# Software-pipelined q/k part splitting and reordered stack and shift moves in the attention, edge-filter and MoE kernel

A Trainium2 kernel in raw Bass, reviewed for correctness before it was run.

## The reference

~~~python
import numpy as np
import jax
import jax.numpy as jnp
def _softmax(x, axis=-1):
    return jax.nn.softmax(x, axis=axis)
def _gelu(x):
    return jax.nn.gelu(x, approximate=True)
def _silu(x):
    return jax.nn.silu(x)
def _sigmoid(x):
    return jax.nn.sigmoid(x)
def _layernorm(x, axis=-1, eps=1e-05):
    m = jnp.mean(x, axis=axis, keepdims=True)
    v = jnp.var(x, axis=axis, keepdims=True)
    return (x - m) / jnp.sqrt(v + eps)
def _scatter_add(tgt, idx, src, axis=0):
    return tgt.at[idx].add(src)
def _segment_sum(src, seg, n):
    return jax.ops.segment_sum(src, seg, n)
kernel_name = 'mk_early_fusion_embed_d1_tok_img1024_r4_f1084b'
def setup_inputs(seed: int=0):
    np.random.seed(seed)
    _w = jnp.asarray
    def _rec_inputs():
        import jax
        import jax.numpy as jnp
        _rk = jax.random.key(seed)
        x = jax.random.uniform(jax.random.fold_in(_rk, 1), (8, 3, 256, 256), jnp.float32, 0.0, 1)
        x_txt = jax.random.randint(jax.random.fold_in(_rk, 51), (8, 128), 0, 31999, jnp.int32)
        return (x, x_txt)
    x, x_txt = _rec_inputs()
    def _L0_tok_setup():
        import jax, jax.numpy as jnp
        import numpy as np
        _GRAY_W = (0.2989, 0.587, 0.114)
        key = jax.random.key(seed)
        x = jax.random.uniform(key, (32, 3, 256, 256), dtype=jnp.float32)
        sx = jnp.array([[-3.0, 0.0, 3.0], [-10.0, 0.0, 10.0], [-3.0, 0.0, 3.0]], dtype=jnp.float32)
        scharr = jnp.stack([sx, sx.T])[:, None, :, :]
        return {'x': x, 'scharr': scharr}
    _L0_tok_all = _L0_tok_setup()
    _L0_tok_in = {k: v for k, v in _L0_tok_all.items() if k in ('scharr',)}
    del _L0_tok_all
    def _L0_txt_setup():
        import jax, jax.numpy as jnp
        import numpy as np
        VOCAB = 8000
        EMBED = 256
        RANK = 16
        ALPHA = 16
        SCALING = ALPHA / RANK
        key = jax.random.key(seed)
        k_x, k_w, k_a = jax.random.split(key, 3)
        x = jax.random.randint(k_x, (4, 1024), 0, VOCAB, dtype=jnp.int32)
        base_weight = jax.random.normal(k_w, (EMBED, VOCAB), dtype=jnp.float32) * 0.02
        lora_A = jax.random.normal(k_a, (VOCAB, RANK), dtype=jnp.float32) * 0.02
        lora_B = jnp.zeros((RANK, EMBED), dtype=jnp.float32)
        return {'x': x, 'base_weight': base_weight, 'lora_A': lora_A, 'lora_B': lora_B}
    _L0_txt_all = _L0_txt_setup()
    _L0_txt_in = {k: v for k, v in _L0_txt_all.items() if k in ('base_weight', 'lora_A', 'lora_B')}
    del _L0_txt_all
    def _L0_attn_setup():
        import jax, jax.numpy as jnp
        import numpy as np
        DIM_EMB = 256
        NUM_HEADS = 16
        DIM_HEAD = DIM_EMB // NUM_HEADS
        key = jax.random.key(seed)
        k1, k2, k3 = jax.random.split(key, 3)
        x = jax.random.normal(k1, (4, 512, DIM_EMB), dtype=jnp.float32)
        w_qkv = jax.random.normal(k2, (3 * NUM_HEADS * DIM_HEAD, DIM_EMB), dtype=jnp.float32) * DIM_EMB ** (-0.5)
        w_out = jax.random.normal(k3, (DIM_EMB, NUM_HEADS * DIM_HEAD), dtype=jnp.float32) * (NUM_HEADS * DIM_HEAD) ** (-0.5)
        return {'x': x, 'w_qkv': w_qkv, 'w_out': w_out}
    _L0_attn_all = _L0_attn_setup()
    _L0_attn_in = {k: v for k, v in _L0_attn_all.items() if k in ('w_qkv', 'w_out')}
    del _L0_attn_all
    def _L0_ffn_setup():
        import jax, jax.numpy as jnp
        import numpy as np
        B, S, D, E, F, K = (4, 256, 256, 8, 704, 1)
        key = jax.random.key(seed)
        ks = jax.random.split(key, 8)
        sc = 0.02
        return {'x_bsD': jax.random.normal(ks[0], (B, S, D), jnp.float32), 'router_DE': jax.random.normal(ks[1], (D, E), jnp.float32) * sc, 'w1_eDF': jax.random.normal(ks[2], (E, D, F), jnp.float32) * sc, 'w3_eDF': jax.random.normal(ks[3], (E, D, F), jnp.float32) * sc, 'w2_eFD': jax.random.normal(ks[4], (E, F, D), jnp.float32) * sc, 'ws1_DF': jax.random.normal(ks[5], (D, F), jnp.float32) * sc, 'ws3_DF': jax.random.normal(ks[6], (D, F), jnp.float32) * sc, 'ws2_FD': jax.random.normal(ks[7], (F, D), jnp.float32) * sc}
    _L0_ffn_all = _L0_ffn_setup()
    _L0_ffn_in = {k: v for k, v in _L0_ffn_all.items() if k in ('router_DE', 'w1_eDF', 'w3_eDF', 'w2_eFD', 'ws1_DF', 'ws3_DF', 'ws2_FD')}
    del _L0_ffn_all
    return {'x': x, 'x_txt': x_txt, 'L0_tok_scharr': _L0_tok_in['scharr'], 'L0_txt_base_weight': _L0_txt_in['base_weight'], 'L0_txt_lora_A': _L0_txt_in['lora_A'], 'L0_txt_lora_B': _L0_txt_in['lora_B'], 'L0_attn_w_qkv': _L0_attn_in['w_qkv'], 'L0_attn_w_out': _L0_attn_in['w_out'], 'L0_ffn_router_DE': _L0_ffn_in['router_DE'], 'L0_ffn_w1_eDF': _L0_ffn_in['w1_eDF'], 'L0_ffn_w3_eDF': _L0_ffn_in['w3_eDF'], 'L0_ffn_w2_eFD': _L0_ffn_in['w2_eFD'], 'L0_ffn_ws1_DF': _L0_ffn_in['ws1_DF'], 'L0_ffn_ws3_DF': _L0_ffn_in['ws3_DF'], 'L0_ffn_ws2_FD': _L0_ffn_in['ws2_FD']}
def reference(x, x_txt, L0_tok_scharr, L0_txt_base_weight, L0_txt_lora_A, L0_txt_lora_B, L0_attn_w_qkv, L0_attn_w_out, L0_ffn_router_DE, L0_ffn_w1_eDF, L0_ffn_w3_eDF, L0_ffn_w2_eFD, L0_ffn_ws1_DF, L0_ffn_ws3_DF, L0_ffn_ws2_FD):
    import jax
    import jax.numpy as jnp
    def _L0_tok_ref(x, scharr):
        import jax, jax.numpy as jnp
        import numpy as np
        _GRAY_W = (0.2989, 0.587, 0.114)
        w = jnp.asarray(_GRAY_W, dtype=x.dtype)
        gray = jnp.einsum('bchw,c->bhw', x, w)[:, None]
        edges = jax.lax.conv_general_dilated(gray, scharr, window_strides=(1, 1), padding='SAME', dimension_numbers=('NCHW', 'OIHW', 'NCHW'))
        abs_edges = jnp.sqrt(jnp.square(edges))
        edge = abs_edges.sum(axis=1) / 2
        return edge
    def _L0_txt_ref(x, base_weight, lora_A, lora_B):
        import jax, jax.numpy as jnp
        import numpy as np
        VOCAB = 8000
        EMBED = 256
        RANK = 16
        ALPHA = 16
        SCALING = ALPHA / RANK
        x_emb = base_weight.T[x]
        lora = jnp.einsum('bsr,re->bse', lora_A[x], lora_B)
        return x_emb + lora * SCALING
    def _L0_attn_ref(x, w_qkv, w_out):
        import jax, jax.numpy as jnp
        import numpy as np
        DIM_EMB = 256
        NUM_HEADS = 16
        DIM_HEAD = DIM_EMB // NUM_HEADS
        b, t, _ = x.shape
        scale = DIM_HEAD ** (-0.5)
        qkv = jnp.einsum('bte,fe->btf', x, w_qkv)
        qkv = qkv.reshape(b, t, 3, NUM_HEADS, DIM_HEAD)
        q, k, v = (qkv[:, :, 0], qkv[:, :, 1], qkv[:, :, 2])
        scores = jnp.einsum('bihd,bjhd->bhij', q, k) * scale
        weights = jax.nn.softmax(scores, axis=-1)
        attn = jnp.einsum('bhij,bjhd->bhid', weights, v)
        concat = attn.transpose(0, 2, 1, 3).reshape(b, t, NUM_HEADS * DIM_HEAD)
        return jnp.einsum('btf,ef->bte', concat, w_out)
    def _L0_ffn_ref(x_bsD, router_DE, w1_eDF, w3_eDF, w2_eFD, ws1_DF, ws3_DF, ws2_FD):
        import jax, jax.numpy as jnp
        import numpy as np
        B, S, D, E, F, K = (4, 256, 256, 8, 704, 1)
        b, s, d = x_bsD.shape
        a = b * s
        x_aD = x_bsD.reshape(a, d)
        scores_aE = x_aD @ router_DE
        vals_aK, idx_aK = jax.lax.top_k(scores_aE, K)
        masked_aE = jnp.full_like(scores_aE, -jnp.inf).at[jnp.arange(a)[:, None], idx_aK].set(vals_aK)
        gates_Ea = jax.nn.sigmoid(masked_aE).T
        routed_in_EaD = jax.lax.stop_gradient(gates_Ea[:, :, None] * x_aD[None, :, :])
        mid_EaF = jax.nn.silu(jnp.einsum('ead,edf->eaf', routed_in_EaD, w1_eDF)) * jnp.einsum('ead,edf->eaf', routed_in_EaD, w3_eDF)
        routed_out_EaD = jnp.einsum('eaf,efd->ead', mid_EaF, w2_eFD)
        shared_aD = jax.nn.silu(x_aD @ ws1_DF) * (x_aD @ ws3_DF) @ ws2_FD
        out_aD = shared_aD + routed_out_EaD.sum(axis=0)
        return out_aD.reshape(b, s, d)
    h = _L0_tok_ref(x, L0_tok_scharr)
    h = jnp.concatenate([h, _L0_txt_ref(x_txt, L0_txt_base_weight, L0_txt_lora_A, L0_txt_lora_B)], axis=1)
    h = h + _L0_attn_ref(_layernorm(h, axis=-1), L0_attn_w_qkv, L0_attn_w_out)
    h = h + _L0_ffn_ref(_layernorm(h, axis=-1), L0_ffn_router_DE, L0_ffn_w1_eDF, L0_ffn_w3_eDF, L0_ffn_w2_eFD, L0_ffn_ws1_DF, L0_ffn_ws3_DF, L0_ffn_ws2_FD)
    return h
_drawn_inputs = setup_inputs
def setup_inputs(seed=0):
    import zlib
    import numpy as np
    out = dict(_drawn_inputs(seed))
    spreads = {'L0_txt_lora_B': (0.0, 0.1)}
    factors = {'L0_ffn_router_DE': 8.0,
     'L0_ffn_w1_eDF': 8.0,
     'L0_ffn_w3_eDF': 8.0,
     'L0_ffn_w2_eFD': 8.0,
     'L0_ffn_ws1_DF': 4.722,
     'L0_ffn_ws3_DF': 4.672,
     'L0_ffn_ws2_FD': 4.692}
    for name, (base, spread) in spreads.items():
        noise = np.random.default_rng([zlib.crc32(name.encode()), seed]).standard_normal(out[name].shape)
        drawn = base * np.exp(spread * noise) if base else spread * noise
        out[name] = jnp.asarray(drawn.astype(out[name].dtype))
    for name, factor in factors.items():
        out[name] = (out[name] * factor).astype(out[name].dtype)
    return out
~~~

## The kernel before

This version passed the check below.

Parts that the change does not touch are left out, as marked.

~~~python
from contextlib import ExitStack
import concourse.bass as bass
from concourse import mybir
ALU = mybir.AluOpType
ACT = mybir.ActivationFunctionType
AX = mybir.AxisListType
F32 = mybir.dt.float32
F32R = mybir.dt.float32r
BF16 = mybir.dt.bfloat16
I32 = mybir.dt.int32
P = 128
EPS = 1e-5
GRAY = (0.2989, 0.587, 0.114)
USES = [
    (0, "attn_back", 3, -1), (0, "shift", 1, 0),
    (1, "xT", 0, 1), (1, "xT", 1, 1),
    (2, "attnT", 0, -1), (2, "attnT", 1, -1),
    (3, "qk", 0, 1), (4, "qk", 2, 1), (4, "proj", 0, -1), (5, "qk", 1, 1), (5, "proj", 1, -1),
    (6, "qk", 3, 1), (6, "shift", 2, 0), (6, "proj", 2, -1),
    (8, "attn_back", 0, 0),
    (9, "x2T", 0, -1), (9, "x2T", 1, -1),
    (10, "router", 0, -1),
# ... lines 23 to 35 left out
BANK = {(what, n): i % 3 for i, (_, what, n, _) in enumerate(USES)}
PROLOGUE = [("loraT", 0), ("loraT", 1), ("lora", 0), ("lora", 1), ("lora", 2), ("lora", 3),
# ... lines 38 to 41 left out
PLACE = {("qk", 0): 0, ("qk", 2): 1, ("qk", 1): 2, ("qk", 3): 3}
HALVES = 24
class Signal:
    def __init__(self, sem, per, by=1):
        self.sem, self.per, self.by = sem, per, by
    def at(self, batch, n=None):
        return (batch * self.per + (self.per if n is None else n + 1)) * self.by
def embed_block_moe_kernel(nc, x, x_txt, scharr, base_rows, lora_A, lora_B, w_qkvT, w_outT, router,
                           w1, w3, w2, ws1, ws3, ws2, out):
    NB, C, IMG, D = x.shape
    TXT = x_txt.shape[1]
    TOK = IMG + TXT
    NT = TOK // P
    HEADS = 16
    DH = D // HEADS
    VOCAB, RANK = lora_A.shape
    E, _, F = w1.shape
    NF = (F + P - 1) // P
    FT = [min(P, F - P * f) for f in range(NF)]
    DC = D // P
    G = 4
    NG = HEADS // G
    NTOK = NB * TOK
    COLS = NB * NT
    TILES = NTOK // P + E - 1
    HF = F // 2
    PARTS = [(0, 0), (0, 1), (0, 2), (1, 0), (1, 1), (2, 0)]
    KROWS = len(PARTS) * DH
    assert TILES % 2 == 1 and NT == 3 and DC == 2 and DH == 16 and KROWS + 3 <= P and HF <= 512 and HF % 2 == 0
    parts_dram = nc.dram_tensor("parts_dram", [3, 4, P, TOK], BF16).ap()
    shift_dram = nc.dram_tensor("shift_dram", [3, HEADS, TOK], BF16).ap()
    gated_dram = nc.dram_tensor("gated_dram", [NB, TOK, D], F32).ap()
    ctx = ExitStack()
    with ctx:
        def sb(name, shape, dt, scope=ctx):
            return scope.enter_context(nc.sbuf_tensor(name, shape, dt))
        def ps(name, shape, dt):
            return ctx.enter_context(nc.psum_tensor(name, shape, dt))
        def signal(name, per, by=1):
            return Signal(ctx.enter_context(nc.semaphore(name)), per, by)
        def sem(name):
            return ctx.enter_context(nc.semaphore(name))
# ... lines 84 to 124 left out
        xn = sb("xn", [P, NT, D], F32)
        xn2 = sb("xn2", [P, NT, D], F32)
        xT = [sb(f"xT_{s}", [P, DC, TOK], F32R) for s in ("high", "low")]
        attnT = [sb(f"attnT_{s}", [P, DC, TOK], F32R) for s in ("high", "low")]
        x2T = attnT
        mid = [sb(f"mid_{s}", [P, NF, TOK], F32R) for s in ("high", "low")]
        mid_f = sb("mid_f", [P, 2, TOK], F32)
        tanh = sb("tanh", [P, 2, TOK], F32)
        half_u = sb("half_u", [P, TOK], F32)
        rest = sb("rest", [P, TOK], F32)
        attn = sb("attn", [P, NT, D], F32)
        ot = sb("ot", [P, TOK], F32)
        stats = sb("stats", [P, 2, NT, 6], F32)
        mv = sb("mv", [P, 2, NT, 2], F32)
        rstd = sb("rstd", [P, 2, NT], F32)
        smax = sb("smax", [P, NT, G], F32)
        smax_r = sb("smax_r", [P, NT, G], F32)
        shift_p = sb("shift_p", [P, NT, 3, G], BF16)
        shift_T = sb("shift_T", [3 * G, TOK], BF16)
# ... lines 144 to 151 left out
        wd = [sb(f"wd_{s}", [P, NF, D], F32R) for s in ("high", "low")]
        ids = sb("ids", [P, NB], I32)
        ids_n = sb("ids_n", [P, NB], I32)
        consts_made = sem("consts_made")
# ... lines 156 to 175 left out
        KINDS = {"attn_back": 4, "shift": 4, "xT": 2, "attnT": 2, "qk": 4, "proj": 3, "x2T": 2,
# ... lines 177 to 233 left out
        mid_row = xn[:, :, :].rearrange("p t d -> p (t d)")[:, 0:F]
        mid_e = mid_row.rearrange("p (i n) -> p i n", i=2)
        midT_e = xn2[:, :, :].rearrange("p t d -> p (t d)")
        t_room = tanh[:, :, :].rearrange("p i t -> p (i t)")
        rt_a = t_room[:, 0:COLS * E].rearrange("p (c e) -> p c e", c=COLS)
        rt_e24 = t_room[:, COLS * E:2 * COLS * E].rearrange("p (e c) -> p e c", e=E)
        rt_te = t_room[:, 2 * COLS * E:2 * COLS * E + TILES * E].rearrange("p (t e) -> p t e", t=TILES)
        rt_ee = t_room[:, 640:640 + E * E].rearrange("p (e c) -> p e c", e=E)
        rt_b = half_u[:, 0:P]
        rt_small = rest[:, 0:64]
        rt_i = rest[:, 64:128].bitcast(I32)
        onehot = rest[:, 128:128 + COLS * E // 2].bitcast(BF16).rearrange("p (c e) -> p c e", c=COLS)
        tile_hot = attn[:, :, :].rearrange("p t d -> p (t d)")[:, 0:COLS * TILES].rearrange("p (c t) -> p c t", c=COLS)
        tile_val = mid_f[:, :, :].rearrange("p i t -> p (i t)")[:, 0:COLS * TILES].bitcast(BF16)\
            .rearrange("p (c i t) -> p c i t", c=COLS, i=2)
        slot_hot = xn[:, :, :].rearrange("p t d -> p (t d)").bitcast(BF16).rearrange("p (c s) -> p c s", c=12)
        slot_i = sb("slot_i", [P, 4], I32)
        minus_half = sb("minus_half", [P, NT], F32)
        router_T = half_u[0:E, :]
        gated_rows = gated_dram.rearrange("b t d -> (b t) d")
        out_rows = out.rearrange("b t d -> (b t) d")
# ... lines 255 to 261 left out
        LOW_AT = {12 + f: f for f in range(NF)}
# ... lines 263 to 273 left out
        def wait_bank(pe, phase, j, what, n):
# ... lines 275 to 289 left out
            pe.wait_ge(taken[kind].sem, taken[kind].at(batch, PLACE.get((kind, m), m)))
        def bank(what, n):
            return work[:, BANK[what, n], :]
        def head_rows(g):
# ... lines 294 to 296 left out
        def _(sp):
# ... lines 298 to 303 left out
                             x[bass.ds(b, 1)].rearrange("a c (p r) w -> p (a c) (r w)", r=2)
                             ).then_inc(x_loaded.sem, 16)
            def load_halo(b):
                if isinstance(b, int) and b == 0:
                    sp.wait_ge(picture0_step, 3)
                else:
                    sp.wait_ge(product_added.sem, product_added.at(b - 1, 1))
                sp.dma_start(gray[1:P, 0, 1:D + 1], gray[0:P - 1, 2, 1:D + 1]).then_inc(halo_in.sem, 16)
                sp.dma_start(gray[0:P - 1, 3, 1:D + 1], gray[1:P, 1, 1:D + 1]).then_inc(halo_in.sem, 16)
            def write_parts(b):
                if not (isinstance(b, int) and b == 0):
                    for g in range(NG):
                        sp.wait_ge(stack_in[g].sem, stack_in[g].at(b - 1))
                for m in (0, 2, 1, 3):
                    sp.wait_ge(parts_made.sem, parts_made.at(b, PLACE["qk", m]))
                    sp.dma_start(parts_dram[:, m].rearrange("a p t -> p a t"), parts[:, :, m, :]
                                 ).then_inc(parts_out.sem, 16)
            def load_stack(b, g):
                sp.wait_ge(parts_out.sem, parts_out.at(b))
                sp.sem_inc(sp_passed, 1)
                if not (isinstance(b, int) and b == 0):
                    sp.wait_ge(st_made.sem, st_made.at(b - 1, 12 * g + 11))
                m, row = head_rows(g)
                for i, (pq, pk) in enumerate(PARTS):
                    for dst, part, tile in ((q_st, pq, m), (k_st, pk, 2 + m)):
                        sp.dma_start(dst[DH * i:DH * i + DH, G * g:G * g + G, :],
                                     parts_dram[part, tile, row:row + G * DH, :]
                                     .rearrange("(h d) t -> d h t", d=DH)).then_inc(stack_in[g].sem, 16)
            def move_shift(b, g):
                sp.wait_ge(taken["shift"].sem, taken["shift"].at(b, g))
                sp.dma_start(shift_dram[:, G * g:G * g + G, :], shift_T[:, :]).then_inc(shift_out.sem, 16)
                sp.wait_ge(shift_out.sem, shift_out.at(b, g))
                for a in range(3):
                    sp.dma_start(q_st[KROWS + a:KROWS + a + 1, G * g:G * g + G, :],
                                 shift_dram[a:a + 1, G * g:G * g + G, :]).then_inc(shift_in[g].sem, 16)
            def store_rows(dram, picture, text, b, done):
                pic = dram[bass.ds(b, 1), 0:IMG, :].rearrange("a (p r) d -> p (a r) d", r=2)
                sp.dma_start(pic, picture).then_inc(done.sem, 16)
                txt = dram[bass.ds(b, 1), IMG:TOK, :].rearrange("a p d -> p (a d)")
                sp.dma_start(txt, text).then_inc(done.sem, 16)
            def store_gated(b):
# ... lines 345 to 366 left out
            load_x(1)
            sp.wait_ge(w_split, 1)
            load_weight(2, raw[0][:, 0:DC * F].rearrange("p (c n) -> p c n", c=DC),
                        ws1.rearrange("(c p) n -> p c n", p=P))
            sp.wait_ge(w_split, 3)
            load_weight(3, raw[1][:, 0:DC * F].rearrange("p (c n) -> p c n", c=DC),
                        ws3.rearrange("(c p) n -> p c n", p=P))
            load_halo(1)
            load_x(2)
            write_parts(0)
            load_stack(0, 0)
            sp.wait_ge(w_split, 4)
            load_weight(4, raw[0][:, 0:(NF - 1) * D].rearrange("p (c n) -> p c n", c=NF - 1),
                        ws2[0:(NF - 1) * P, :].rearrange("(c p) n -> p c n", p=P))
            load_weight(4, raw[0][0:FT[-1], (NF - 1) * D:NF * D], ws2[(NF - 1) * P:F, :])
            for g in range(1, NG):
                load_stack(0, g)
            move_shift(0, 0)
            def body(j, front, back, conv, load, carry):
                f, b = j + 1, j - 1
                if carry:
                    load_stack(j, 3)
                move_shift(j, 1)
                if conv:
                    load_halo(j + 2)
                if load:
                    load_x(j + 3)
                if front:
                    write_parts(f)
                if front:
                    load_stack(f, 0)
                move_shift(j, 2)
                if back:
                    store_gated(b)
                if front:
                    load_stack(f, 1)
                move_shift(j, 3)
                if front:
                    load_stack(f, 2)
                    move_shift(f, 0)
                if back:
                    store_out(b)
            body(0, True, False, True, True, False)
            with sp.Fori(1, NB - 3) as j:
                body(j, True, True, True, True, True)
            body(NB - 3, True, True, True, False, True)
            body(NB - 2, True, True, False, False, True)
            body(NB - 1, False, True, False, False, True)
            def load_expert(e):
# ... lines 416 to 440 left out
        def _(pool):
# ... lines 442 to 458 left out
            def add_product(b, n):
                pool.wait_ge(product_made.sem, product_made.at(b - 1, n))
                if not (isinstance(b, int) and b == 1 and n == 0):
                    pool.wait_ge(product_added.sem, product_added.at(b - 1, n - 1))
                into = gray[:, 1:3, 1:D + 1] if n < 2 else edge[:, (n - 2) // 8]
                nc.gpsimd.tensor_tensor(into, into, product[:, n % 2], ALU.add).then_inc(product_added.sem, 1)
            def norm_scale(which, b):
                pool.wait_ge(ln_aggr[which].sem, ln_aggr[which].at(b))
                pool.sem_inc(pool_passed, 1)
                nc.gpsimd.tensor_scalar(rstd[:, which, :], mv[:, which, :, 1], EPS, None, ALU.add
                                        ).then_inc(ln_rstd[which].sem, 1)
                pool.wait_ge(ln_rstd[which].sem, ln_rstd[which].at(b, 0))
                nc.gpsimd.tensor_tensor(rstd[:, which, :], rstd[:, which, :], minus_half[:, :], ALU.pow
                                        ).then_inc(ln_rstd[which].sem, 1)
            def low_mid(b, f):
                n = FT[f]
                pool.wait_ge(mid_high.sem, mid_high.at(b, f))
                nc.gpsimd.tensor_tensor(mid[1][0:n, f, :], mid_f[0:n, f % 2, :], mid[0][0:n, f, :].bitcast(F32),
                                        ALU.subtract).then_inc(mid_low.sem, 1)
            def part3(b, m):
                n = PLACE["qk", m]
                pool.wait_ge(part2_made.sem, part2_made.at(b, n))
                nc.gpsimd.tensor_tensor(parts[:, 2, m, :], rest[:, :], parts[:, 1, m, :], ALU.subtract
                                        ).then_inc(parts_made.sem, 1)
            pool.wait_ge(ids_step, 3)
            for b in range(NB):
                nc.gpsimd.indirect_dma_start(lora_a[:, b, :], None, lora_A[:, :],
                                             bass.IndirectOffsetOnAxis(ids[:, b:b + 1], 0)).then_inc(lora_in, 16)
            for b in range(NB):
                nc.gpsimd.indirect_dma_start(h[:, NT * b + 2, :], None, base_rows[:, :],
                                             bass.IndirectOffsetOnAxis(ids[:, b:b + 1], 0)).then_inc(text_in, 16)
            const(nc.gpsimd.memset(v_sb, 1.0))
            pool.wait_ge(consts_made, made_n[0])
            const(nc.gpsimd.memset(k_st[KROWS:KROWS + 3], 1.0))
            pool.wait_ge(consts_made, made_n[0])
            assert made_n[0] == CORE_CONSTS
            norm_scale(0, 0)
            for n in range(2):
                add_product(1, n)
            for m in (0, 2, 1, 3):
                part3(0, m)
            for n in range(2, 18):
                add_product(1, n)
            const(nc.gpsimd.iota(iota_p[:, :], [[1, P]], base=0, channel_multiplier=0, allow_small_or_imprecise_dtypes=True))
            const(nc.gpsimd.iota(iota_t[:, :], [[1, TILES]], base=0, channel_multiplier=0, allow_small_or_imprecise_dtypes=True))
            const(nc.gpsimd.iota(iota_e[:, :], [[1, E]], base=-E, channel_multiplier=0, allow_small_or_imprecise_dtypes=True))
            const(nc.gpsimd.iota(iota_k[:, :], [[P, COLS]], base=0, channel_multiplier=0, allow_small_or_imprecise_dtypes=True))
            const(nc.gpsimd.memset(lower_e[:, :, :], 1.0))
            pool.wait_ge(consts_made, made_n[0])
            const(nc.gpsimd.affine_select(out=lower_e[:, :, :], in_=lower_e[:, :, :], compare_op=ALU.is_gt, fill=0.0,
                                          base=0, pattern=[[1, E], [-1, E]], channel_multiplier=0))
            const(nc.gpsimd.iota(token[:, :, 0:2], [[TOK, NB], [1, 2]], base=-NTOK, channel_multiplier=2))
            const(nc.gpsimd.iota(token[:, :, 2:3], [[TOK, NB]], base=IMG - NTOK, channel_multiplier=1))
            assert made_n[0] == CONSTS
            norm_scale(0, 1)
            def body(j, front, back, conv):
                b, c = j - 1, j + 2
                for q in range(HALVES):
                    if q == 0 and conv:
                        add_product(c, 0)
                        add_product(c, 1)
                    for at_q, what, n, _ in USES:
                        if at_q == q and what == "qk" and front:
                            part3(j + 1, n)
                    if q == 8 and back:
                        norm_scale(1, b)
                    if q in LOW_AT and back:
                        low_mid(b, LOW_AT[q])
                    if 4 <= q < 20 and conv:
                        add_product(c, q - 2)
                    if q == 21 and conv:
                        norm_scale(0, c)
            body(0, True, False, True)
            with pool.Fori(1, NB - 2) as j:
                body(j, True, True, True)
            body(NB - 2, True, True, False)
            body(NB - 1, False, True, False)
            norm_scale(1, NB - 1)
            for f in range(NF):
                low_mid(NB - 1, f)
            def gather(k, i):
                nc.gpsimd.indirect_dma_start(xg[:, i, :], None, gated_rows,
                                             bass.IndirectOffsetOnAxis(slot_i[:, i:i + 1], 0),
                                             bounds_check=NTOK - 1, oob_is_err=False).then_inc(row_in[i], 16)
            def pick_slots(k, i, n):
                nc.gpsimd.tensor_copy(slot_i[:, i:i + 1], slot_of[:, bass.ds(k, 1)]).then_inc(slot_picked, 1)
                pool.wait_ge(slot_picked, n)
                pool.sem_inc(pool_passed, 1)
            def scatter(k, i, n):
# ... lines 548 to 552 left out
                nc.gpsimd.indirect_dma_start(out_rows, bass.IndirectOffsetOnAxis(slot_i[:, 2 + i:3 + i], 0), y_e[:, i, :],
                                             None, bounds_check=NTOK - 1, oob_is_err=False, compute_op=ALU.add
                                             ).then_inc(row_out[i], 16)
            nc.gpsimd.memset(xg, 0.0).then_inc(row_cleared, 1)
            pool.wait_ge(row_cleared, 1)
            pool.wait_ge(routed, 1)
# ... lines 559 to 585 left out
        def _(act):
            def begin_gray(b):
                act.wait_ge(x_loaded.sem, x_loaded.at(b))
                if isinstance(b, int) and b == 1:
                    act.wait_ge(picture0_step, PICTURE0)
                nc.scalar.activation(gray[:, 1:3, 1:D + 1], x_in[:, 0], ACT.Copy, scale=GRAY[0]
                                     ).then_inc(gray_begun.sem, 1)
            def make_product(b, n):
                if not (isinstance(b, int) and b == 1 and n < 2):
                    act.wait_ge(product_added.sem, product_added.at(b - 1, n - 2))
# ... lines 596 to 599 left out
                else:
                    f, k = divmod(n - 2, 8)
                    nc.scalar.activation(product[:, n % 2], gray_rows(k + 1), ACT.Copy, scale=taps[:, f, k + 1:k + 2]
                                         ).then_inc(product_made.sem, 1)
            def first_taps(b):
                act.wait_ge(halo_in.sem, halo_in.at(b))
                act.wait_ge(edge_step.sem, edge_step.at(b - 1))
# ... lines 607 to 617 left out
            def copy_high(kind, n, b, dst):
                act.wait_ge(made[kind].sem, made[kind].at(b, n))
                nc.scalar.activation(dst[0][:, n, :], bank(kind, n)[:, 0:TOK], ACT.Copy).then_inc(high[kind].sem, 1)
            def copy_ot(j, g):
                act.wait_ge(pv_made.sem, pv_made.at(j, 3 * g + 2))
                if not (isinstance(j, int) and j == 0 and g == 0):
                    act.wait_ge(made["attn_back"].sem, made["attn_back"].at(j, g - 1))
                nc.scalar.activation(ot[:, :], pv_ps[:, 0:TOK], ACT.Copy).then_inc(ot_copied.sem, 1)
            def copy_shift(b, g):
                act.wait_ge(made["shift"].sem, made["shift"].at(b, g))
                if not (isinstance(b, int) and b == 0 and g == 0):
                    act.wait_ge(shift_out.sem, shift_out.at(b, g - 1))
                nc.scalar.activation(shift_T[:, :], bank("shift", g).bitcast(BF16)[0:3 * G, 0:TOK], ACT.Copy
                                     ).then_inc(taken["shift"].sem, 1)
            def part1(b, m):
                n = PLACE["qk", m]
                act.wait_ge(made["qk"].sem, made["qk"].at(b, n))
                if not (isinstance(b, int) and b == 0):
                    act.wait_ge(parts_out.sem, parts_out.at(b - 1))
                nc.scalar.activation(parts[:, 0, m, :], bank("qk", m)[:, 0:TOK], ACT.Copy).then_inc(high["qk"].sem, 1)
            def part2(b, m):
                n = PLACE["qk", m]
                act.wait_ge(taken["qk"].sem, taken["qk"].at(b, n))
                nc.scalar.activation(parts[:, 1, m, :], rest[:, :], ACT.Copy).then_inc(part2_made.sem, 1)
            def copy_v(b, t):
                act.wait_ge(made["v"].sem, made["v"].at(b, t))
                if not (isinstance(b, int) and b == 0):
                    act.wait_ge(pv_made.sem, pv_made.at(b - 1))
                nc.scalar.activation(v_sb[:, t, :, 0:DH], bank("v", t)[:, 0:D].rearrange("p (h d) -> p h d", h=HEADS),
                                     ACT.Copy).then_inc(taken["v"].sem, 1)
            def tanh_of(b, f):
                act.wait_ge(made["gate"].sem, made["gate"].at(b, f))
                act.wait_ge(taken["gate"].sem, taken["gate"].at(b, f - 2) if f >= 2 else taken["gate"].at(b - 1))
                n = FT[f]
                nc.scalar.activation(tanh[0:n, f % 2, :], bank("gate", f)[0:n, 0:TOK], ACT.Tanh, scale=0.5
                                     ).then_inc(tanh_made.sem, 1)
            def high_mid(b, f):
# ... lines 655 to 657 left out
                n = FT[f]
                nc.scalar.activation(mid[0][0:n, f, :], mid_f[0:n, f % 2, :], ACT.Copy).then_inc(mid_high.sem, 1)
            def gate_exponential(b):
                act.wait_ge(best_found.sem, best_found.at(b))
# ... lines 662 to 674 left out
            for m in (0, 2, 1, 3):
                part1(0, m)
                part2(0, m)
            first_taps(1)
            for n in range(2, 18):
                make_product(1, n)
            copy_shift(0, 0)
            act.wait_ge(consts_made, CORE_CONSTS)
            for t in range(NT):
                copy_v(0, t)
            act.wait_ge(w_split, SPLITS)
            def body(j, front, back, conv, end=False):
                f, b, c = j + 1, j - 1, j + 2
                for q in range(HALVES):
                    if not end:
                        exps(j, q // 2, q % 2)
                    if q in (6, 12, 18) and not end:
                        copy_ot(j, q // 6 - 1)
                    if q == 0 and conv:
                        begin_gray(c)
                        make_product(c, 0)
                        make_product(c, 1)
                    if q == 4 and conv:
                        first_taps(c)
                    if 4 <= q < 20 and conv:
                        make_product(c, q - 2)
                    for at_q, what, n, ahead in USES:
                        if at_q != q or not {1: front, 0: not end, -1: back}[ahead]:
                            continue
                        if what == "shift":
                            copy_shift(j + ahead, n)
                        elif what == "xT":
                            copy_high("xT", n, f, xT)
                        elif what == "attnT":
                            if n == 0 and not (isinstance(b, int) and b == 0):
                                act.wait_ge(made["up"].sem, made["up"].at(b - 1))
                            copy_high("attnT", n, b, attnT)
                        elif what == "x2T":
                            if n == 0:
                                act.wait_ge(made["proj"].sem, made["proj"].at(b))
                            copy_high("x2T", n, b, x2T)
                        elif what == "qk":
                            part1(f, n)
                            part2(f, n)
                        elif what == "router":
                            act.wait_ge(router_made.sem, router_made.at(b))
                            if not (isinstance(b, int) and b == 0):
                                act.wait_ge(taken["up"].sem, taken["up"].at(b - 1))
                            nc.scalar.activation(router_T, bank("router", 0)[0:E, 0:TOK], ACT.Copy
                                                 ).then_inc(router_copied.sem, 1)
                        elif what == "gate":
                            tanh_of(b, n)
                            if n == 0:
                                gate_exponential(b)
                            if n >= 1:
                                high_mid(b, n - 1)
                    if q == 17 and back:
                        high_mid(b, NF - 1)
                if not end:
                    copy_ot(j, 3)
                if front:
                    for t in range(NT):
                        copy_v(f, t)
            body(0, True, False, True)
            with act.Fori(1, NB - 2) as j:
                body(j, True, True, True)
            body(NB - 2, True, True, False)
            body(NB - 1, False, True, False)
            body(NB, False, True, False, end=True)
            def e_transposed(k):
                act.wait_ge(e_xT, k + 1)
                if not (isinstance(k, int) and k == 0):
                    act.wait_ge(e_up, k)
                nc.scalar.activation(xT_e, pv_ps[:, 0:D], ACT.Copy).then_inc(e_xT_copied, 1)
            def e_gate(k):
                act.wait_ge(e_gate_made, k + 1)
# ... lines 751 to 753 left out
            def e_mid_transposed(k):
                act.wait_ge(e_midT, k + 1)
                if not (isinstance(k, int) and k == 0):
                    act.wait_ge(e_down, k)
                nc.scalar.activation(midT_e[:, 0:4 * P], work[:, 0, :], ACT.Copy).then_inc(e_midT_a, 1)
            def e_result(k, i):
                act.wait_ge(e_down, k + 1)
                if not (isinstance(k, int) and k < 2):
                    act.wait_ge(row_out[i], (k - i) * 8)
                nc.scalar.activation(y_e[:, i, :], work[:, 2, 0:D], ACT.Copy).then_inc(e_y, 1)
            e_transposed(0)
            e_gate(0)
# ... lines 766 to 785 left out
        def _(dve):
            V = nc.vector
# ... lines 788 to 794 left out
            def split(dst, src, loaded, count):
# ... lines 796 to 798 left out
                dve.wait_ge(w_high, splits[0])
                V.tensor_tensor(dst[1], src, dst[0].bitcast(F32), ALU.subtract).then_inc(w_split, 1)
            def as3(room_, c):
                return room_.rearrange("p (c n) -> p c n", c=c)
            def edges(b):
# ... lines 804 to 811 left out
                V.tensor_tensor(h[:, bass.ds(b * NT, 2), :], edge[:, 0], edge[:, 1], ALU.add).then_inc(edge_step.sem, 1)
            def norm_stats(which, b, tiles=range(NT)):
                if not (isinstance(b, int) and b == 0):
                    dve.wait_ge(ln_done[which].sem, ln_done[which].at(b - 1))
                dve.sem_inc(dve_passed, 1)
                for t in tiles:
                    V.bn_stats(stats[:, which, t, :], h[:, bass.ds(b * NT + t, 1), :].rearrange("p a d -> p (a d)")
                               ).then_inc(ln_stats[which].sem, 1)
                if NT - 1 not in tiles:
                    return
                for t in range(NT):
# ... lines 823 to 825 left out
            def norm_apply(which, b, dst):
                dve.wait_ge(ln_rstd[which].sem, ln_rstd[which].at(b))
                for t in range(NT):
                    V.tensor_scalar(dst[:, t, :], h[:, bass.ds(b * NT + t, 1), :].rearrange("p a d -> p (a d)"),
                                    mv[:, which, t, 0:1], rstd[:, which, t:t + 1], ALU.subtract, ALU.mult
                                    ).then_inc(ln_done[which].sem, 1)
            def low_part(kind, n, b, dst):
                dve.wait_ge(high[kind].sem, high[kind].at(b, n))
                V.tensor_tensor(dst[1][:, n, :], bank(kind, n)[:, 0:TOK], dst[0][:, n, :].bitcast(F32), ALU.subtract
                                ).then_inc(taken[kind].sem, 1)
            def rest_of(b, m):
                n = PLACE["qk", m]
                dve.wait_ge(high["qk"].sem, high["qk"].at(b, n))
                if not (isinstance(b, int) and b == 0 and n == 0):
                    dve.wait_ge(parts_made.sem, parts_made.at(b, n - 1))
                V.tensor_tensor(rest[:, :], bank("qk", m)[:, 0:TOK], parts[:, 0, m, :], ALU.subtract
                                ).then_inc(taken["qk"].sem, 1)
            def maxima(b, g, i):
                hh, t = divmod(i, NT)
                n = 12 * g + i
                if i == 0 and not (isinstance(b, int) and b == 0 and g == 0):
                    dve.wait_ge(shift_split.sem, shift_split.at(b, g - 1))
                dve.wait_ge(smax_made.sem, smax_made.at(b, n))
                V.reduce_max(smax[:, t, hh:hh + 1], sm_ps[:, n % 2, 0:TOK], axis=AX.X).then_inc(smax_found.sem, 1)
            def split_shift(b, g):
                dve.wait_ge(smax_found.sem, smax_found.at(b, 12 * g + 11))
                if not (isinstance(b, int) and b == 0 and g == 0):
                    dve.wait_ge(made["shift"].sem, made["shift"].at(b, g - 1))
                V.tensor_scalar(shift_p[:, :, 0, :], smax[:, :, :], -1.0, None, ALU.mult).then_inc(shift_step.sem, 1)
                dve.wait_ge(shift_step.sem, shift_step.at(b, 3 * g))
                V.scalar_tensor_tensor(out=smax_r[:, :, :], in0=smax[:, :, :], scalar=-1.0, in1=shift_p[:, :, 0, :],
                                       op0=ALU.mult, op1=ALU.subtract).then_inc(shift_step.sem, 1)
                dve.wait_ge(shift_step.sem, shift_step.at(b, 3 * g + 1))
                V.tensor_copy(shift_p[:, :, 1, :], smax_r[:, :, :]).then_inc(shift_step.sem, 1)
# ... lines 860 to 872 left out
            def add_to_rows(kind, b, t):
                dve.wait_ge(made[kind].sem, made[kind].at(b, t))
                row = h[:, bass.ds(b * NT + t, 1), :].rearrange("p a d -> p (a d)")
                V.tensor_tensor(row, bank(kind, t)[:, 0:D], row, ALU.add).then_inc(taken[kind].sem, 1)
            def take_scores(b):
                dve.wait_ge(made["router"].sem, made["router"].at(b))
# ... lines 879 to 884 left out
            def gate_rows(b):
                dve.wait_ge(gate_exp.sem, gate_exp.at(b))
                V.tensor_scalar(gate[:, :], gate[:, :], 1.0, None, ALU.add).then_inc(gate_step.sem, 1)
                dve.wait_ge(gate_step.sem, gate_step.at(b, 0))
                V.reciprocal(gate[:, :], gate[:, :]).then_inc(gate_step.sem, 1)
# ... lines 890 to 893 left out
            def middle(b, f):
# ... lines 895 to 902 left out
                dve.wait_ge(made["up"].sem, made["up"].at(b, f))
                dve.wait_ge(mid_low.sem, mid_low.at(b, f - 2) if f >= 2 else mid_low.at(b - 1))
                V.scalar_tensor_tensor(out=mid_f[0:n, f % 2, :], in0=half_u[0:n, :], scalar=0.5,
                                       in1=bank("up", f)[0:n, 0:TOK], op0=ALU.mult, op1=ALU.mult
# ... lines 907 to 912 left out
            dve.wait_ge(small_in, 32)
            V.tensor_scalar(taps[:, :, :], taps[:, :, :], 0.5, None, ALU.mult).then_inc(taps_halved, 1)
            dve.wait_ge(taps_halved, 1)
            dve.wait_ge(consts_made, FIRST_CONSTS)
# ... lines 917 to 966 left out
            norm_apply(0, 1, xn)
            def body(j, front, back, conv, end=False):
                f, b, c = j + 1, j - 1, j + 2
                for q in range(HALVES):
# ... lines 971 to 1083 left out
            step(V.scalar_tensor_tensor(out=rt_b[:, 32:32 + TILES], in0=work[:, 2, 0:TILES], scalar=64.0,
                                        in1=rt_b[:, 0:TILES], op0=ALU.mult, op1=ALU.add))
            V.tensor_scalar(slot_of[:, :], rt_b[:, 32:32 + TILES], float(NTOK), None, ALU.add).then_inc(routed, 1)
            def e_middle(k):
                dve.wait_ge(e_tanh, k + 1)
# ... lines 1089 to 1108 left out
        def _(pe):
            MM = nc.tensor.matmul
# ... lines 1111 to 1121 left out
            def project_qk(phase, j, b, m):
                wait_bank(pe, phase, j, "qk", m)
                pe.wait_ge(taken["xT"].sem, taken["xT"].at(b))
                three_passes(bank("qk", m)[:, 0:TOK],
                             [([w[:, c, m * P:(m + 1) * P] for w in wqkv], [a[:, c, :] for a in xT]) for c in range(DC)]
                             ).then_inc(made["qk"].sem, 1)
            def project_v(phase, j, b, t):
                wait_bank(pe, phase, j, "v", t)
# ... lines 1130 to 1238 left out
            pe.wait_ge(consts_made, CORE_CONSTS)
            def body(phase, j, front, back, end=False):
                f, b = j + 1, j - 1
                for q in range(HALVES + 1):
# ... lines 1243 to 1370 left out
def kernel(**inputs):
# ... lines 1372 to 1385 left out
    for name, a in laid.items():
        a = _np.ascontiguousarray(a)
        arrays[f"in_{name}_dram"] = a
        args.append(nc.dram_tensor(f"in_{name}_dram", a.shape, _mybir.dt.from_np(a.dtype), kind="ExternalInput").ap())
    shape = (t["x"].shape[0], t["x"].shape[2] + t["x_txt"].shape[1], t["x"].shape[3])
    args.append(nc.dram_tensor("out_0_dram", shape, _mybir.dt.float32, kind="ExternalOutput").ap())
# ... lines 1392 to 1395 left out
~~~

## The change

The change shortens the chain that turns each batch's q and k projections into three bf16 parts and brings them back as stacked rows. `rest` gets two halves so that consecutive tiles overlap, and `part2` and `part3` run one half-step after `part1`. The stack of head group 0 is loaded once tiles 0 and 2 are in DRAM, instead of after all four. The shift move is divided into a send and a bring so that other DMAs fill the round trip, and ScalarE does its edge-filter products after the work that other engines wait for.

~~~diff
--- before.py
+++ after.py
@@ -130,9 +130,9 @@
         mid = [sb(f"mid_{s}", [P, NF, TOK], F32R) for s in ("high", "low")]
         mid_f = sb("mid_f", [P, 2, TOK], F32)
         tanh = sb("tanh", [P, 2, TOK], F32)
         half_u = sb("half_u", [P, TOK], F32)
-        rest = sb("rest", [P, TOK], F32)
+        rest = sb("rest", [P, 2, TOK], F32)
         attn = sb("attn", [P, NT, D], F32)
         ot = sb("ot", [P, TOK], F32)
         stats = sb("stats", [P, 2, NT, 6], F32)
         mv = sb("mv", [P, 2, NT, 2], F32)
@@ -239,11 +239,11 @@
         rt_e24 = t_room[:, COLS * E:2 * COLS * E].rearrange("p (e c) -> p e c", e=E)
         rt_te = t_room[:, 2 * COLS * E:2 * COLS * E + TILES * E].rearrange("p (t e) -> p t e", t=TILES)
         rt_ee = t_room[:, 640:640 + E * E].rearrange("p (e c) -> p e c", e=E)
         rt_b = half_u[:, 0:P]
-        rt_small = rest[:, 0:64]
-        rt_i = rest[:, 64:128].bitcast(I32)
-        onehot = rest[:, 128:128 + COLS * E // 2].bitcast(BF16).rearrange("p (c e) -> p c e", c=COLS)
+        rt_small = rest[:, 0, 0:64]
+        rt_i = rest[:, 0, 64:128].bitcast(I32)
+        onehot = rest[:, 0, 128:128 + COLS * E // 2].bitcast(BF16).rearrange("p (c e) -> p c e", c=COLS)
         tile_hot = attn[:, :, :].rearrange("p t d -> p (t d)")[:, 0:COLS * TILES].rearrange("p (c t) -> p c t", c=COLS)
         tile_val = mid_f[:, :, :].rearrange("p i t -> p (i t)")[:, 0:COLS * TILES].bitcast(BF16)\
             .rearrange("p (c i t) -> p c i t", c=COLS, i=2)
         slot_hot = xn[:, :, :].rearrange("p t d -> p (t d)").bitcast(BF16).rearrange("p (c s) -> p c s", c=12)
@@ -309,18 +309,18 @@
                 else:
                     sp.wait_ge(product_added.sem, product_added.at(b - 1, 1))
                 sp.dma_start(gray[1:P, 0, 1:D + 1], gray[0:P - 1, 2, 1:D + 1]).then_inc(halo_in.sem, 16)
                 sp.dma_start(gray[0:P - 1, 3, 1:D + 1], gray[1:P, 1, 1:D + 1]).then_inc(halo_in.sem, 16)
-            def write_parts(b):
-                if not (isinstance(b, int) and b == 0):
+            def write_parts(b, tiles):
+                if tiles[0] == 0 and not (isinstance(b, int) and b == 0):
                     for g in range(NG):
                         sp.wait_ge(stack_in[g].sem, stack_in[g].at(b - 1))
-                for m in (0, 2, 1, 3):
+                for m in tiles:
                     sp.wait_ge(parts_made.sem, parts_made.at(b, PLACE["qk", m]))
                     sp.dma_start(parts_dram[:, m].rearrange("a p t -> p a t"), parts[:, :, m, :]
                                  ).then_inc(parts_out.sem, 16)
             def load_stack(b, g):
-                sp.wait_ge(parts_out.sem, parts_out.at(b))
+                sp.wait_ge(parts_out.sem, parts_out.at(b, 1 if g == 0 else None))
                 sp.sem_inc(sp_passed, 1)
                 if not (isinstance(b, int) and b == 0):
                     sp.wait_ge(st_made.sem, st_made.at(b - 1, 12 * g + 11))
                 m, row = head_rows(g)
@@ -328,11 +328,12 @@
                     for dst, part, tile in ((q_st, pq, m), (k_st, pk, 2 + m)):
                         sp.dma_start(dst[DH * i:DH * i + DH, G * g:G * g + G, :],
                                      parts_dram[part, tile, row:row + G * DH, :]
                                      .rearrange("(h d) t -> d h t", d=DH)).then_inc(stack_in[g].sem, 16)
-            def move_shift(b, g):
+            def send_shift(b, g):
                 sp.wait_ge(taken["shift"].sem, taken["shift"].at(b, g))
                 sp.dma_start(shift_dram[:, G * g:G * g + G, :], shift_T[:, :]).then_inc(shift_out.sem, 16)
+            def bring_shift(b, g):
                 sp.wait_ge(shift_out.sem, shift_out.at(b, g))
                 for a in range(3):
                     sp.dma_start(q_st[KROWS + a:KROWS + a + 1, G * g:G * g + G, :],
                                  shift_dram[a:a + 1, G * g:G * g + G, :]).then_inc(shift_in[g].sem, 16)
@@ -372,39 +373,45 @@
             load_weight(3, raw[1][:, 0:DC * F].rearrange("p (c n) -> p c n", c=DC),
                         ws3.rearrange("(c p) n -> p c n", p=P))
             load_halo(1)
             load_x(2)
-            write_parts(0)
+            write_parts(0, (0, 2))
             load_stack(0, 0)
+            write_parts(0, (1, 3))
             sp.wait_ge(w_split, 4)
             load_weight(4, raw[0][:, 0:(NF - 1) * D].rearrange("p (c n) -> p c n", c=NF - 1),
                         ws2[0:(NF - 1) * P, :].rearrange("(c p) n -> p c n", p=P))
             load_weight(4, raw[0][0:FT[-1], (NF - 1) * D:NF * D], ws2[(NF - 1) * P:F, :])
             for g in range(1, NG):
                 load_stack(0, g)
-            move_shift(0, 0)
+            send_shift(0, 0)
+            bring_shift(0, 0)
             def body(j, front, back, conv, load, carry):
                 f, b = j + 1, j - 1
                 if carry:
                     load_stack(j, 3)
-                move_shift(j, 1)
+                send_shift(j, 1)
+                bring_shift(j, 1)
                 if conv:
                     load_halo(j + 2)
                 if load:
                     load_x(j + 3)
                 if front:
-                    write_parts(f)
+                    write_parts(f, (0, 2))
+                    load_stack(f, 0)
+                    write_parts(f, (1, 3))
+                send_shift(j, 2)
+                bring_shift(j, 2)
+                send_shift(j, 3)
                 if front:
-                    load_stack(f, 0)
-                move_shift(j, 2)
+                    load_stack(f, 1)
+                bring_shift(j, 3)
                 if back:
                     store_gated(b)
                 if front:
-                    load_stack(f, 1)
-                move_shift(j, 3)
-                if front:
+                    send_shift(f, 0)
                     load_stack(f, 2)
-                    move_shift(f, 0)
+                    bring_shift(f, 0)
                 if back:
                     store_out(b)
             body(0, True, False, True, True, False)
             with sp.Fori(1, NB - 3) as j:
@@ -477,9 +484,9 @@
                                         ALU.subtract).then_inc(mid_low.sem, 1)
             def part3(b, m):
                 n = PLACE["qk", m]
                 pool.wait_ge(part2_made.sem, part2_made.at(b, n))
-                nc.gpsimd.tensor_tensor(parts[:, 2, m, :], rest[:, :], parts[:, 1, m, :], ALU.subtract
+                nc.gpsimd.tensor_tensor(parts[:, 2, m, :], rest[:, n % 2, :], parts[:, 1, m, :], ALU.subtract
                                         ).then_inc(parts_made.sem, 1)
             pool.wait_ge(ids_step, 3)
             for b in range(NB):
                 nc.gpsimd.indirect_dma_start(lora_a[:, b, :], None, lora_A[:, :],
@@ -516,13 +523,13 @@
                 for q in range(HALVES):
                     if q == 0 and conv:
                         add_product(c, 0)
                         add_product(c, 1)
+                    if q == 7 and back:
+                        norm_scale(1, b)
                     for at_q, what, n, _ in USES:
-                        if at_q == q and what == "qk" and front:
+                        if at_q == q - 1 and what == "qk" and front:
                             part3(j + 1, n)
-                    if q == 8 and back:
-                        norm_scale(1, b)
                     if q in LOW_AT and back:
                         low_mid(b, LOW_AT[q])
                     if 4 <= q < 20 and conv:
                         add_product(c, q - 2)
@@ -637,9 +644,9 @@
                 nc.scalar.activation(parts[:, 0, m, :], bank("qk", m)[:, 0:TOK], ACT.Copy).then_inc(high["qk"].sem, 1)
             def part2(b, m):
                 n = PLACE["qk", m]
                 act.wait_ge(taken["qk"].sem, taken["qk"].at(b, n))
-                nc.scalar.activation(parts[:, 1, m, :], rest[:, :], ACT.Copy).then_inc(part2_made.sem, 1)
+                nc.scalar.activation(parts[:, 1, m, :], rest[:, n % 2, :], ACT.Copy).then_inc(part2_made.sem, 1)
             def copy_v(b, t):
                 act.wait_ge(made["v"].sem, made["v"].at(b, t))
                 if not (isinstance(b, int) and b == 0):
                     act.wait_ge(pv_made.sem, pv_made.at(b - 1))
@@ -689,16 +696,11 @@
                     if not end:
                         exps(j, q // 2, q % 2)
                     if q in (6, 12, 18) and not end:
                         copy_ot(j, q // 6 - 1)
-                    if q == 0 and conv:
-                        begin_gray(c)
-                        make_product(c, 0)
-                        make_product(c, 1)
-                    if q == 4 and conv:
-                        first_taps(c)
-                    if 4 <= q < 20 and conv:
-                        make_product(c, q - 2)
+                    for at_q, what, n, _ in USES:
+                        if at_q == q - 1 and what == "qk" and front:
+                            part2(f, n)
                     for at_q, what, n, ahead in USES:
                         if at_q != q or not {1: front, 0: not end, -1: back}[ahead]:
                             continue
                         if what == "shift":
@@ -714,9 +716,8 @@
                                 act.wait_ge(made["proj"].sem, made["proj"].at(b))
                             copy_high("x2T", n, b, x2T)
                         elif what == "qk":
                             part1(f, n)
-                            part2(f, n)
                         elif what == "router":
                             act.wait_ge(router_made.sem, router_made.at(b))
                             if not (isinstance(b, int) and b == 0):
                                 act.wait_ge(taken["up"].sem, taken["up"].at(b - 1))
@@ -729,8 +730,16 @@
                             if n >= 1:
                                 high_mid(b, n - 1)
                     if q == 17 and back:
                         high_mid(b, NF - 1)
+                    if q == 0 and conv:
+                        begin_gray(c)
+                        make_product(c, 0)
+                        make_product(c, 1)
+                    if q == 4 and conv:
+                        first_taps(c)
+                    if 4 <= q < 20 and conv:
+                        make_product(c, q - 2)
                 if not end:
                     copy_ot(j, 3)
                 if front:
                     for t in range(NT):
@@ -835,11 +844,11 @@
                                 ).then_inc(taken[kind].sem, 1)
             def rest_of(b, m):
                 n = PLACE["qk", m]
                 dve.wait_ge(high["qk"].sem, high["qk"].at(b, n))
-                if not (isinstance(b, int) and b == 0 and n == 0):
-                    dve.wait_ge(parts_made.sem, parts_made.at(b, n - 1))
-                V.tensor_tensor(rest[:, :], bank("qk", m)[:, 0:TOK], parts[:, 0, m, :], ALU.subtract
+                if not (isinstance(b, int) and b == 0 and n < 2):
+                    dve.wait_ge(parts_made.sem, parts_made.at(b, n - 2))
+                V.tensor_tensor(rest[:, n % 2, :], bank("qk", m)[:, 0:TOK], parts[:, 0, m, :], ALU.subtract
                                 ).then_inc(taken["qk"].sem, 1)
             def maxima(b, g, i):
                 hh, t = divmod(i, NT)
                 n = 12 * g + i
~~~

## The check

The check is the build for the chip, then a run in the instruction-level simulator with its race detector on. The run must end, and the outputs must be finite and agree with the reference within bounds. The ways it can end:

A. it passes
B. a data race: two accesses to the same memory (SBUF, PSUM or DRAM) that nothing orders, a PSUM bank conflict among them
C. a semaphore race: a wait that different increments can meet, or an increment or clear that is not ordered with a wait and can change what the wait sees
D. deadlock or hang: instructions wait on each other for ever, whether the build finds the cycle, the simulator stops, or the run times out
E. NaN or inf turns up in an output or on the way
F. wrong values: finite, but they differ from the reference by more than the check allows
G. a read of memory that was never written or still holds another tile's data, or an access out of bounds
H. the build refuses the kernel: no space, an operand or instruction that the hardware rules do not allow, or a check of the builder such as low-precision accumulation
I. the chip stops the program with an error

## The review, before the run

**`rest`, now two halves.** VectorE writes `rest[:, n % 2, :]` in `rest_of`; ScalarE reads it in `part2` and GpSimd in `part3`. The write waits for `parts_made.at(b, n - 2)`.
- With four per batch the wait value is 4b+n-1. For n=0 that is 4b-1, so n=0, 1 and 2 of the previous batch are finished, and n=2 was the last user of half 0. For n=1 it is 4b, so n=3 is finished, the last user of half 1.
- Only b=0 with n<2 skips the wait, and nothing has used those halves yet.
- `part3` waits for `part2_made`, so `parts_made` also covers the ScalarE read.
- The routing views all moved to `rest[:, 0, ...]` and end at column 224 of 384. Routing follows the last `part3` through `write_parts`, the stack loads and the score matmuls.

**`parts`.** `part1` still waits for `parts_out.at(b - 1)`, which covers all four stores. `part2` comes later in the same queue and `part3` follows it.

**`parts_dram` and `parts_out`.**
- `load_stack(b, 0)` waits for (4b+2)·16. Only the stores of tiles 0 and 2 have been issued by then, because `write_parts(f, (1, 3))` comes later in the same queue. No other increment can meet the wait.
- Group 0 needs tiles `m` and `2 + m` with m=0, exactly the first pair in `PLACE`. Later groups wait for all four.
- The second pair overwrites tiles 1 and 3. The `stack_in[g].at(b - 1)` waits for all g come with the first pair, ahead of it in the same queue.
- This assumes `parts_out` counts four per batch by 16. The definition is not shown, but the four DMAs with `then_inc(parts_out.sem, 16)` agree.

**Shift path.**
- Sends still run 1, 2, 3, then 0 of the next batch, so `shift_out.at(b, g)` keeps its meaning. Each bring comes before the next send, so one send is outstanding at a time.
- `shift_T` is guarded by `shift_out.at(b, g - 1)`.
- Each `bring_shift(b, g)` still follows `load_stack(b, g)` in the queue, so its `st_made` wait protects the old `q_st` rows.

**Deadlock, by half-step q.**
- The qk tiles fall at q=3, 4, 5, 6, so `part2` and `part3` fall at 4, 5, 6, 7.
- `rest_of` at q=5 needs GpSimd's q=4, and at q=6 its q=5. ScalarE's `part2` at q needs VectorE's q-1.
- `make_product(c, q-2)` needs `add_product(c, q-4)`, from GpSimd's q-2.
- The sync queue stalls on `parts_made.at(f, 3)` until GpSimd's q=7. Group 2's shift is needed about q=12, at six half-steps per group.
- `send_shift(j, 3)` now precedes `load_stack(f, 1)`, which waits for `st_made.at(j, 23)`; both are needed about q=18.
- `store_gated` still precedes `send_shift(f, 0)`.

**Least trusted place.** `norm_scale(1, b)` now stands at q=7, ahead of `part3` of the last tile. GpSimd blocks there on VectorE's statistics, which need the third projection, at q=6. Until then `parts_made` n=3 and `add_product(c, 5)` are held. ScalarE first needs the latter in `make_product(c, 7)`, at the end of q=9. VectorE's remaining `rest_of` needs only n=1, already done. The statistics must come before x2T at q=9, so no cycle appears, although VectorE's loop body is hidden.

**ScalarE order.** `begin_gray` and `make_product` move behind the same half-step's copies. `load_halo(j + 2)` does not wait for anything behind them in a cycle: `send_shift(j, 1)` needs only `copy_shift(j, 1)`, which now comes first.

**Space.** `rest` grows by 384·4 = 1536 bytes per partition. The Trainium skill's SBUF page gives about 208 KiB usable per partition. The many aliased buffers suggest a tight fit, and the full allocation list is not shown.

**Numerics and unwritten memory.** The arithmetic is the same operation for operation, and every half of `rest` is written before it is read.

Chances: A 0.85, B 0.04, C 0.01, D 0.05, E 0.005, F 0.01, G 0.005, H 0.025, I 0.005.

Forecast: A

## The result

The version passed the check.

## Which parts matter

Each of these was run through the same check:

- the change without its part at lines 520 to 700 (from `for at_q, what, n, _ in USES:`) of the kernel before: was refused by the build ("AssertionError: activation free size mismatch: AP[0] has 384 elements per partition, AP[1] has 768 elements per partition /   line 1406, in kernel: embed_block_moe_kernel(nc, *args) /   line 592, in embed_block_moe_kernel: @block.scalar")
- the change without its part at lines 718 to 841 (from `part2(f, n)`) of the kernel before: was refused by the build ("AssertionError: tensor_tensor free size mismatch: AP[0] has 768 elements per partition, AP[1] has 384 elements per partition /   line 1394, in kernel: embed_block_moe_kernel(nc, *args) /   line 787, in embed_block_moe_kernel: @block.vector")

## Why

The version passed, so the build accepted the space and the simulator found neither race nor stall. The changed lines show why; some ends lie in lines left out.

**Reuse of `rest`.** VectorE writes `rest[:, n % 2, :]` after `dve.wait_ge(parts_made.sem, parts_made.at(b, n - 2))`. With four per batch, `at` gives 4b+n-1.
- For n=0 that is 4b-1, so tile n=2 of the batch before, the last user of half 0, is finished.
- For n=1 it is 4b, which covers n=3 and half 1.
- `part3` itself waits for `part2_made`, so this one count covers both readers, ScalarE and GpSimd.

With `n - 2` over a single `rest`, VectorE could overwrite a tile still being read, a race. All three engines index by `n`, the place in the order 0, 2, 1, 3. Had one used `m % 2`, tile 2 (n=1) would have been sought in half 0. Both slips: not run.

**The early load of group 0.** `sp.wait_ge(parts_out.sem, parts_out.at(b, 1 if g == 0 else None))` waits for (4b+2)·16.
- The 4b earlier stores have all landed, since the later stack loads of the batch before waited for the full count in the same queue.
- Only tiles 0 and 2 of this batch have been issued, because `write_parts(f, (1, 3))` comes after the load.

So only those two stores can meet the count. Had all four been issued first, increments of a third store could have helped meet it (not run).

**Overwriting `parts_dram`.** The wait for `stack_in[g].at(b - 1)`, over all four groups, now stands under `tiles[0] == 0`. The second pair has no such wait of its own (it still waits for `parts_made`), but it follows the first in the same queue. Calling the pairs in the other order would have left the first stores unguarded (not run).

**Split shift.** Sends run 1, 2, 3, then 0 of the next batch, and each bring precedes the next send. So `shift_out.at(b, g)` has one open send to count. Each `bring_shift(b, g)` follows `load_stack(b, g)`, so that load's `st_made` wait still protects the old `q_st` rows.

**Delayed part2 and part3.** The q/k tiles stand at q=3 to 6, so the tests `at_q == q - 1` fire at 4 to 7, inside the 24 half-steps. No tile drops out of a trip. A tile at q=23 would have been lost, and its `parts_made` count would never have come (not run).

**Progress.** At q=7 GpSimd blocks in `norm_scale(1, b)` before the last `part3`. The statistics need the third projection, at q=6. VectorE's last `rest_of` needs from GpSimd nothing later than n=1, which GpSimd finished at its q=5. `first_taps(c)` waits for the halo, and `load_halo` waits for products 0 and 1, which ScalarE makes at q=0.

**What the runs settle.** Both runs with a part left out were refused by the build, in the scalar and in the vector block. In each, an access still written `rest[:, :]` met a tensor with 384 elements per partition, while the new `rest` has 768. They show that shape and indices must change together. They say nothing of whether the delay, the `n - 2` wait or the queue order is needed, since neither reached the simulator. The pass also does not isolate the move of `norm_scale`; the VectorE and TensorE bodies that would close that argument are mostly left out.

## On a chip

No run on a chip and no timing is shown, so neither the result there nor a gain in speed is established. The Trainium skill's DMA page says that DMAs in flight on one semaphore can meet a wait meant for an earlier one, and that only the full count means the data landed; by the code's queue order the new `parts_out` wait keeps to that.

## The review in hindsight

The forecast was right. Two worked counts decided it: `parts_made` at 4b-1 and 4b for the halves of `rest`, and (4b+2)·16 for `parts_out`, together with the remark that the second pair of stores "comes later in the same queue". The place it trusted least, `norm_scale` at q=7, was argued by the half-step of each need, and it said openly that VectorE's body is left out, so the printed code does not fully close it.

One step was incomplete. On the ScalarE order it wrote that "`load_halo(j + 2)` does not wait for anything behind them in a cycle: `send_shift(j, 1)` needs only `copy_shift(j, 1)`". That covers only the DMA ahead in the queue. `load_halo` has its own wait, `sp.wait_ge(product_added.sem, product_added.at(b - 1, 1))`, which needs products 0 and 1, and the change moved both to the end of q=0. In the printed ScalarE code the wait for the halo, in `first_taps(c)`, comes only at q=4, after both products, so this wait closes no cycle there; that was the fact to state.

## What to carry to other kernels

When a buffer becomes two, check that the writer's index, every reader's index and the distance of the reuse wait all follow the same order of tiles; here the build caught only the shape. When a DMA wait drops to part of a batch's count, confirm by queue order that the count takes in, in full, every DMA issued on that semaphore before the wait, since the Trainium skill's DMA page warns that a later DMA's increments can fill an earlier count. A run that the build refuses for a free size mismatch tells nothing about ordering.
